# A change to a kernel

A Trainium2 kernel in raw Bass. Each change is traced through the code before it is run; then its result is given, and at the end why.

## The inputs

The reference program's inputs, by name, type and shape:

~~~text
x: float32 [8, 112, 256]
ctx_1024: float32 [8, 375, 256]
mask_Bx1xS2_ik0: int32 [8, 1, 375]
L0_attn_in_proj_w: float32 [1024, 256]
L0_attn_conv_w: float32 [512, 1, 4]
L0_attn_conv_b: float32 [512]
L0_attn_x_proj_w: float32 [96, 512]
L0_attn_dt_head_w: float32 [512, 64]
L0_attn_dt_head_b: float32 [512]
L0_attn_out_proj_w: float32 [256, 512]
L0_attn_D: float32 [512]
L0_xattn_Wq: float32 [256, 256]
L0_xattn_bq: float32 [256]
L0_xattn_Wk: float32 [256, 256]
L0_xattn_bk: float32 [256]
L0_xattn_Wv: float32 [256, 256]
L0_xattn_bv: float32 [256]
L0_xattn_Wo: float32 [256, 256]
L0_xattn_bo: float32 [256]
L0_ffn_gate_w: float32 [8, 256]
L0_ffn_shared_gate: float32 [512, 256]
L0_ffn_shared_up: float32 [512, 256]
L0_ffn_shared_down: float32 [256, 512]
L0_ffn_r_gate: float32 [8, 512, 256]
L0_ffn_r_up: float32 [8, 512, 256]
L0_ffn_r_down: float32 [8, 256, 512]
~~~

## The kernel

This version passes the check below. Parts that the changes do not touch are left out, as marked.

~~~python
import numpy as np
import concourse.bass as bass
from concourse import mybir
from contextlib import ExitStack
B, L, DM = 8, 112, 256
DI, N, R, W = 512, 16, 64, 4
S2 = 375
H, DK = 16, 16
F, E = 512, 8
P = 128
C = DI // P
MC = DM // P
T = B * L
HT = T // 2
HL = L // 2
# ... lines 16 to 21 stand in the diff
ARENA = 21500
TURN = 8
LEAD = 2
# ... lines 25 to 28 left out
I32 = mybir.dt.int32
ALU = mybir.AluOpType
ACT = mybir.ActivationFunctionType
AX = mybir.AxisListType
def spread(ap, axis, n):
    a = ap.unsqueeze(axis)
    shape = list(a.shape)
    shape[axis] = n
    return a.broadcast_to(shape)
def decoder_kernel(nc, io, out):
    with ExitStack() as ctx:
        def sb(name, shape, dt=F32):
            return ctx.enter_context(nc.sbuf_tensor(name, shape, dt))
        def sem(name):
            return ctx.enter_context(nc.semaphore(name))
        bank = [ctx.enter_context(nc.psum_tensor(f"bank{i}", [P, 512], F32)) for i in range(8)]
        ident = sb("ident", [P, P])
        neg_ident = sb("neg_ident", [P, P])
        ones = sb("ones", [P, P])
# ... lines 48 to 58 left out
        step_gain = sb("step_gain", [P, L])
        conv_w = sb("conv_w", [P, C, W])
        vecs = sb("vecs", [P, 3, C])
# ... lines 62 to 72 stand in the diff
        def field(n):
            at_rec[0] += n
            return slice(at_rec[0] - n, at_rec[0])
        MASKS = N
# ... lines 77 to 83 stand in the diff
        ks_all = arena[:, 0:L * BN].rearrange("p (t n) -> p t n", t=L)
        m_g = sb("m_g", [P, C, N + 1, B])
        m_b = sb("m_b", [P, C, P])
        s_b = sb("s_b", [P, C, P])
        outer = sb("outer", [P, C, BN])
# ... lines 89 to 109 left out
        at = [0]
        def take(n):
            at[0] += n
            assert at[0] <= ARENA, at[0]
            return arena[:, at[0] - n:at[0]]
# ... lines 115 to 123 left out
        k_sq = take(L * B).rearrange("p (t b) -> p t b", b=B)
        ks_t = take(P)[0:L, :]
        kd_row = y_a[:, 0:LP].rearrange("p t c b -> p (t c b)")[:, 0:L * N].rearrange("p (t n) -> p t n", n=N)
        sp_a = x_in.rearrange("p c t b -> p (c t b)")[:, 0:HL * C * B]
        sp_e = x_in.rearrange("p c t b -> p (c t b)")[:, HL * C * B:2 * HL * C * B]
# ... lines 129 to 140 stand in the diff
        at[0] = 0
        y_g = take(C * T).rearrange("p (c b t) -> p c b t", c=C, b=B)
        prob_t = [y_g.rearrange("p c b t -> p (c b t)")[:, i * KC * 4 * L:(i + 1) * KC * 4 * L]
# ... lines 144 to 151 stand in the diff
        row_max = [take(P) for _ in range(2)]
        o_raw = take(4 * L).rearrange("p (g q) -> p g q", g=4)
        assert at[0] <= L * BN
        rec_flat = rec[:, :, :].rearrange("p t f -> p (t f)")
        k_t = [rec_flat[:, i * 4 * S2:(i + 1) * 4 * S2].rearrange("p (g s) -> p g s", g=4) for i in range(2)]
        v_at, v_n = 2 * 4 * S2, KC * H * 32
        v_t = [rec_flat[:, v_at + i * v_n:v_at + (i + 1) * v_n].rearrange("p (k h e) -> p k h e", k=KC, h=H) for i in range(2)]
        mask_f = rec_flat[:, v_at + 2 * v_n:v_at + 2 * v_n + S2]
        q_s = eps_a[:, :, :, :].rearrange("p t c b -> p (t c b)").rearrange("p (g t) -> p g t", g=4)
        mask_i = [sb(f"mask_i{i}", [P, S2], I32) for i in range(2)]
# ... lines 162 to 185 stand in the diff
        conv_ready, conv_step, x_ready = sem("conv_ready"), sem("conv_step"), sem("x_ready")
        lo_ready, lo_moved = sem("lo_ready"), sem("lo_moved")
        kq_ready, kq_moved = sem("kq_ready"), sem("kq_moved")
        dt_ready, sp_act, sp_dve = sem("dt_ready"), sem("sp_act"), sem("sp_dve")
        tab, row_done, row_moved = sem("tab"), sem("row_done"), sem("row_moved")
        kt_ready, kt_moved, sq_ready, sq_moved = sem("kt_ready"), sem("kt_moved"), sem("sq_ready"), sem("sq_moved")
        base_ready, err_ready, g_ready, y_saved = sem("base_ready"), sem("err_ready"), sem("g_ready"), sem("y_saved")
        e_copied, a_ready, mgm_ready = sem("e_copied"), sem("a_ready"), sem("mgm_ready")
        mg_ready, ur_ready, v_ready = sem("mg_ready"), sem("ur_ready"), sem("v_ready")
        trace1_ready, gram1_ready, spread_ready = sem("trace1_ready"), sem("gram1_ready"), sem("spread_ready")
        trace_ready, gram_ready, bd_ready = sem("trace_ready"), sem("gram_ready"), sem("bd_ready")
# ... lines 197 to 202 left out
        now_ready, ma0_ready = sem("now_ready"), sem("ma0_ready")
        att_in, ctx_in = sem("att_in"), [sem("ctx_in0"), sem("ctx_in1")]
        y_step, yb_half, yb_ready, proj_ready, qb_ready = sem("y_step"), sem("yb_half"), sem("yb_ready"), sem("proj_ready"), sem("qb_ready")
        h1_ready, h2_ready, ln, std_ready, x1_ready = sem("h1_ready"), sem("h2_ready"), sem("ln"), sem("std_ready"), sem("x1_ready")
        x1b_ready, x1t_ready, x1t_moved, x1t_copied = sem("x1b_ready"), sem("x1t_ready"), sem("x1t_moved"), sem("x1t_copied")
        kp_ready, kp_moved, vp_ready, vp_moved = sem("kp_ready"), sem("kp_moved"), sem("vp_ready"), sem("vp_moved")
        qp_ready, q_moved, q_copied, msk = sem("qp_ready"), sem("q_moved"), sem("q_copied"), sem("msk")
        qbd_ready, sc_ready, max_ready, mxt_ready = sem("qbd_ready"), sem("sc_ready"), sem("max_ready"), sem("mxt_ready")
        qa_ready, qmx_ready, st_ready, exp_ready = sem("qa_ready"), sem("qmx_ready"), sem("st_ready"), sem("exp_ready")
        pv_ready, o_copied, ot_ready, inv_ready, att_ready = sem("pv_ready"), sem("o_copied"), sem("ot_ready"), sem("inv_ready"), sem("att_ready")
        cleared = sem("cleared")
# ... lines 214 to 231 stand in the diff
                sp.dma_start(dst[:, :], io[name]).then_inc(const_in, 16)
            sp.dma_start(block_mask[:, :, :], io["c_bmask"]).then_inc(const_in, 16)
            sp.dma_start(pick[:, :], io["c_pick"]).then_inc(const_in, 16)
            sp.dma_start(spread_u[:, :], io["c_spread"]).then_inc(const_in, 16)
            sp.dma_start(tile_mask[:, :], io["c_tile"]).then_inc(const_in, 16)
            sp.dma_start(xt, io["xt"]).then_inc(pre_in, 16)
            sp.dma_start(w_in, io["w_in"]).then_inc(pre_in, 16)
            sp.dma_start(conv_w[:, :, :], io["conv_w"]).then_inc(const_in, 16)
            sp.dma_start(vecs[:, :, :], io["vecs"]).then_inc(const_in, 16)
            sp.dma_start(w_dt_lo, io["w_lo"]).then_inc(const_in, 16)
            sp.dma_start(w_k, io["w_k"]).then_inc(const_in, 16)
            sp.dma_start(w_q, io["w_q"]).then_inc(const_in, 16)
            sp.dma_start(w_dt, io["w_dt"]).then_inc(const_in, 16)
            sp.dma_start(w_out[:, :, :], io["w_out"]).then_inc(const_in, 16)
            sp.dma_start(bias_qk[:, :, :], io["bias_qk"]).then_inc(const_in, 16)
            sp.dma_start(bias_rows[:, :, :], io["bias_rows"]).then_inc(const_in, 16)
            sp.wait_ge(kt_moved, 1)
            sp.dma_start(ks_dram, ks_t).then_inc(k_out, 16)
            sp.wait_ge(k_out, 16)
            sp.wait_ge(sp_dve, 2 * 6)
            sp.wait_ge(row_moved, 4)
            sp.wait_ge(sq_moved, 2)
            for q in range(4):
# ... lines 255 to 272 stand in the diff
            sp.wait_ge(y_out, 16 * B)
        @block.tensor
        def _(pe):
            mm = nc.tensor.matmul
# ... lines 277 to 353 left out
            zeros = m_b[:, :, :].rearrange("p c n -> p (c n)")
# ... lines 355 to 451 left out
            def batch(b, par, loads, first=False, last=False):
                nxt = b + 1
                for g in range(4):
# ... lines 455 to 475 left out
                    if last:
                        pe.wait_ge(qa_ready, LEAD + b * 4 + (g + 1))
                    else:
                        pe.wait_ge(kp_moved, LEAD + nxt * 4 + (g + 1))
                    if g < 3:
                        turn_max(b, g + 1)
# ... lines 482 to 488 stand in the diff
            for k in range(KC):
                v_project(0, 0, k, bank[1 + k])
            pe.wait_ge(yb_ready, 1)
            pe.wait_ge(yb_half, 2)
# ... lines 493 to 499 left out
            def turn_rows(src, ready, done, first_bank):
                for b in range(B):
                    if ready is not None:
                        pe.wait_ge(ready, b + 1)
                    for m in range(MC):
                        last = nc.tensor.transpose(bank[first_bank + 2 * m + b // 4][:, (b % 4) * L:(b % 4 + 1) * L],
                                                   src[0:L, b, m * P:(m + 1) * P], ident[0:L, 0:L])
                    last.then_inc(done, 1)
# ... lines 508 to 537 left out
            turn_rows(x2, x2_ready, x2t_ready, 0)
            pe.wait_ge(x2t_moved, 2)
            pe.wait_ge(x2t_copied, 2)
            for b in range(B):
                for m in range(MC):
# ... lines 543 to 584 stand in the diff
            dve.wait_ge(const_in, 16 * 19)
            v.memset(x_in[:, :, 0:W - 1, :], 0.0).then_inc(zeroed, 1)
            v.memset(x_a[:, L:LP], 0.0).then_inc(zeroed, 1)
            v.memset(kq[:, L:LP, 0:B], 0.0).then_inc(zeroed, 1)
            v.memset(kq[:, 0:2, B:2 * B], 0.0).then_inc(zeroed, 1)
            v.memset(rec[:, L - 1, F_NEXT.start:F_TINY.start], 0.0).then_inc(zeroed, 1)
            v.memset(m_g[:, :, :, :], 0.0).then_inc(zeroed, 1)
            v.memset(m_b[:, :, :], 0.0).then_inc(zeroed, 1)
            v.memset(s_b[:, :, :], 0.0).then_inc(zeroed, 1)
# ... lines 594 to 600 left out
            for c in range(C):
# ... lines 602 to 610 left out
                for w in range(W):
                    win = x_in[:, c, w:w + L, :].rearrange("p t b -> p (t b)")
                    if w == 0:
                        ins = v.tensor_scalar(acc_c, win, conv_w[:, c, 0:1], None, ALU.mult)
                    else:
                        dve.wait_ge(conv_step, c * W + w)
                        ins = v.scalar_tensor_tensor(acc_c, win, conv_w[:, c, w:w + 1], acc_c, ALU.mult, ALU.add)
# ... lines 618 to 754 left out
            def layer_norm(src, src_ready, rows_per, dst, n, done):
                for b in range(B):
                    dve.wait_ge(src_ready, b // rows_per + 1)
                    v.bn_stats(stat[0:L, 6 * b:6 * b + 6], src[0:L, b, :]).then_inc(ln, 1)
                for b in range(B):
                    dve.wait_ge(ln, n * 17 + b + 1)
                    v.bn_aggr(mean_var[:, b, :], stat[0:L, 6 * b:6 * b + 6]).then_inc(ln, 1)
                dve.wait_ge(std_ready, n + 1)
                v.reciprocal(stat[0:L, 160:168], stat[0:L, 64:72]).then_inc(ln, 1)
                dve.wait_ge(ln, n * 17 + 17)
                for b in range(B):
                    v.tensor_scalar(dst[0:L, b, :], src[0:L, b, :], mean_var[:, b, 0:1], stat[0:L, 160 + b:161 + b],
                                    ALU.subtract, ALU.mult).then_inc(done, 1)
# ... lines 768 to 825 left out
            for c in range(C):
                v.scalar_tensor_tensor(y_g[:, c], x_a[:, 0:L, c, :].rearrange("p t b -> p b t"), vecs[:, 2, c:c + 1],
                                       y_a[:, 2:LP, c, :].rearrange("p t b -> p b t"), ALU.mult, ALU.add).then_inc(y_step, 1)
            dve.wait_ge(y_step, C)
            for c in range(2, C):
                ins = v.tensor_tensor(y_g[:, c], y_g[:, c], z_a[:, :, c, :].rearrange("p t b -> p b t"), ALU.mult)
            ins.then_inc(yb_ready, 1)
            v.tensor_scalar(q_bias, bias_qk[:, 0, :], DK ** -0.5, None, ALU.mult).then_inc(qb_ready, 1)
            dve.wait_ge(cleared, 4)
            prepare_mask(0, 0, 1)
            for g in range(4):
# ... lines 837 to 843 stand in the diff
                                xb[0:L, 2 * j:2 * j + 2, :], ALU.add).then_inc(h1_ready, 1)
            layer_norm(h1, h1_ready, 2, x1, 0, x1_ready)
            for hf in range(2):
                dve.wait_ge(x1t_ready, 4 * hf + 4)
                v.tensor_copy(x1t[:, 1, hf * HT:(hf + 1) * HT], bank[6 + hf][:, 0:HT]).then_inc(x1t_moved, 1)
            dve.wait_ge(qb_ready, 1)
            for hf in range(2):
                for g in range(2, 4):
                    dve.wait_ge(qp_ready, 4 * hf + g + 1)
                    v.tensor_scalar(q_s[:, g, hf * HT:(hf + 1) * HT], bank[4 * hf + g][:, 0:HT], DK ** -0.5,
                                    q_bias[:, g:g + 1], ALU.mult, ALU.add).then_inc(q_moved, 1)
# ... lines 855 to 864 left out
            def move_turned(dst, ready, moved):
                for hf in range(2):
                    dve.wait_ge(ready, 4 * hf + 4)
                    v.tensor_copy(dst[:, 1, hf * HT:(hf + 1) * HT], bank[2 + hf][:, 0:HT]).then_inc(moved, 1)
# ... lines 869 to 878 left out
            v.tensor_reduce(top_logit[0:L, :], logits, AX.X, ALU.max).then_inc(top, 1)
            dve.wait_ge(top, 1)
            v.tensor_tensor(lg[0:L], logits, spread(top_logit[0:L, :], 2, E), ALU.is_equal).then_inc(top, 1)
            dve.wait_ge(top, 2)
            v.tensor_tensor(lg[0:L], lg[0:L], spread(tie_rank[0:L, :], 1, B), ALU.mult).then_inc(top, 1)
            dve.wait_ge(top, 3)
# ... lines 885 to 918 stand in the diff
            act.wait_ge(const_in, 16 * 19)
            for c in range(C):
                act.wait_ge(conv_step, (c + 1) * W)
                a(x_a[:, 0:L, c, :], conv[:, c % 2, :].rearrange("p (t b) -> p t b", b=B), ACT.Silu,
                  bias=vecs[:, 0, c:c + 1]).then_inc(x_ready, 1)
            for n in range(2 * C):
                c, hf = n // 2, n % 2
                act.wait_ge(xz_ready, 2 * C + n + 1)
                a(z_a[:, hf * HL:(hf + 1) * HL, c, :], bank[n % 4][:, 0:HT].rearrange("p (t b) -> p t b", b=B),
                  ACT.Silu).then_inc(z_done, 1)
# ... lines 929 to 962 left out
            def move_turned(dst, ready, moved, first_bank):
                for hf in range(2):
                    act.wait_ge(ready, 4 * hf + 4)
                    nc.scalar.copy(dst[:, 0, hf * HT:(hf + 1) * HT], bank[first_bank + hf][:, 0:HT]).then_inc(moved, 1)
# ... lines 967 to 982 left out
            for hf in range(2):
                for g in range(2):
                    act.wait_ge(qp_ready, 4 * hf + g + 1)
                    a(q_s[:, g, hf * HT:(hf + 1) * HT], bank[4 * hf + g][:, 0:HT], ACT.Identity,
                      bias=q_bias[:, g:g + 1], scale=DK ** -0.5).then_inc(q_copied, 1)
            batch(0, first=True)
            with act.Fori(1, B) as b:
                batch(b)
            copy_values(B - 1)
            move_turned(at_t, att_t_ready, att_copied, 0)
            deviation(1)
# ... lines 994 to 1008 stand in the diff
            pool.wait_ge(zeroed, 12)
            pool.wait_ge(ks_in, 64)
            pool.wait_ge(row_moved, 4)
            pool.wait_ge(tab, 8)
            with pool.Fori(0, L // 2) as i:
                for par in range(2):
# ... lines 1015 to 1017 left out
                    nc.gpsimd.tensor_copy(now[par][:, 0:REC], rec[:, bass.ds(t, 1), :].rearrange("p o f -> p (o f)")).then_inc(now_ready, 1)
# ... lines 1019 to 1027 left out
                    nc.gpsimd.tensor_tensor(flat_m, flat_m, outer[:, 1:C, :], ALU.add).then_inc(ma_ready, 1)
# ... lines 1029 to 1031 left out
                nc.gpsimd.memset(v_t[par][:, :, :, DK:], 1.0).then_inc(cleared, 1)
                nc.gpsimd.memset(row_max[par], 0.0).then_inc(cleared, 1)
            for c in range(2):
# ... lines 1035 to 1045 stand in the diff
                nc.gpsimd.tensor_tensor(q_bd[g % 2], spread(q_s[:, g, bass.ds(b * L, L)], 1, 4),
                                        spread(head_rows, 2, L), ALU.mult).then_inc(qbd_ready, 1)
            def q_max_blocks(b, g, fresh=False):
                pool.wait_ge(qa_ready, LEAD + b * 4 + (g + 1))
                if not fresh:
                    pool.wait_ge(st_ready, LEAD + b * 4 * KC + KC * (g - 1))
# ... lines 1052 to 1068 left out
            nc.gpsimd.tensor_tensor(xb[0:L], x1[0:L], spread(bias_rows[0:L, 1, :], 1, B), ALU.add).then_inc(x1b_ready, 1)
            q_max_blocks(0, 0, fresh=True)
            batch(0, first=True)
# ... lines 1072 to 1088 stand in the diff
    small = np.zeros((P, 64), f)
    small[:, 0:8] = (p[:, None] % B == np.arange(B))
    small[:, 8:12] = (p[:, None] // 32 == np.arange(4))
    small[:, 16:32] = (p[:, None] // B == np.arange(N))
    small[:, 32:48] = NS_A * small[:, 16:32]
    mask_row, max_row = p % 32 == DK, p % 32 == DK + 1
    small[:, 48] = np.where(mask_row, NEG, np.where(max_row, 0.0, 1.0))
# ... lines 1096 to 1101 stand in the diff
    row_of = 32 * (np.arange(C * B) // B) + np.arange(C * B) % B
    pick = np.concatenate([p[:, None] == row_of, p[:, None] == row_of + B], 1).astype(f)
    return {
        "c_ident": np.eye(P, dtype=f), "c_neg": -np.eye(P, dtype=f), "c_ones": np.ones((P, P), f),
# ... lines 1106 to 1111 stand in the diff
    return w.reshape(-1, n, w.shape[-1]).transpose(1, 0, 2)
def _pad_heads(w):
# ... lines 1114 to 1119 stand in the diff
    i = {k.replace("L0_", ""): np.asarray(a) for k, a in inputs.items()}
    x = i["x"]
    xp = i["attn_x_proj_w"]
    bq, bk = _pad_heads(i["xattn_bq"]), _pad_heads(i["xattn_bk"])
    bq.reshape(H, 32)[:, DK] = DK ** 0.5
    bk.reshape(H, 32)[:, DK] = 1.0
    bk.reshape(H, 32)[:, DK + 1] = 1.0
    arrays = {
# ... lines 1128 to 1139 left out
        "wq": _chunks(_pad_heads(i["xattn_Wq"]).T),
        "wk": _chunks(_pad_heads(i["xattn_Wk"]).T),
        "wv": _chunks(i["xattn_Wv"].T),
        "wo": _chunks(i["xattn_Wo"].T),
# ... lines 1144 to 1152 stand in the diff
    sent, io = {}, {}
    for name, a in arrays.items():
        a = np.ascontiguousarray(a)
        sent[f"in_{name}"] = a
        io[name] = nc.dram_tensor(f"in_{name}", a.shape, mybir.dt.from_np(a.dtype), kind="ExternalInput").ap()
# ... lines 1158 to 1161 left out
~~~

## The check

Each version is built for the chip and then run in the instruction-level simulator with its race detector on. The run must end, and the outputs must be finite and agree with the reference within bounds. A version can fail by a data race, a semaphore race, a deadlock, NaN or inf, wrong values, a read of memory that it has not written, or a refusal by the build. The simulator fills memory that was never written with NaN and refuses most reads of bytes that still belong to an earlier tile. The race detector takes semaphore waits and drains, with what follows from them, as order. Queue order serves between TensorE's matmuls and transposes, except in the row-tile case below; on another engine it does not order a compute instruction's write after an earlier compute instruction's read, whatever the distance. It also counts as data races, when nothing orders them, two engines on one PSUM bank and 32-partition quadrant, reads included; two matmuls from different row tiles of one tiling mode into one bank and quadrant; and two Pool instructions in which different Q7 cores both read or both write the same 16 partitions, the cores being counted from each operand's start partition. A wait on an engine's compute instruction covers its earlier compute instructions. Most reads of SBUF or PSUM bytes last written under another tensor's name are refused, padding included.

## Change 1, to the kernel above

~~~diff
--- before.py
+++ after.py
@@ -16,6 +16,8 @@
 BN = B * N
 KC = 3
 KW = S2 // KC
+NT = (T + E * (P - 1)) // P
+EW = MC * 2 * F + C * DM
 LP = L + 2
 BETA = 0.9
 NS_A, NS_B, NS_C = 3.4445, -4.775, 2.0315
@@ -62,11 +64,21 @@
         bias_qk = sb("bias_qk", [P, 2, 4])
         bias_rows = sb("bias_rows", [P, 2, DM])
         w_out = sb("w_out", [P, C, DM])
-        x_a = sb("x_a", [P, LP, C, B])
-        z_a = sb("z_a", [P, L, C, B])
-        eps_a = sb("eps_a", [P, L, C, B])
-        y_a = sb("y_a", [P, LP, C, B])
-        kq = sb("kq", [P, LP, 2 * B])
+        tables = sb("tables", [P, E * EW])
+        t_at = [0]
+        def table(t, *dims):
+            n = int(np.prod(dims))
+            t_at[0] += t * n
+            flat = tables[:, t_at[0] - t * n:t_at[0]]
+            if len(dims) == 2:
+                return flat.rearrange("p (t c b) -> p t c b", t=t, c=dims[0])
+            return flat.rearrange("p (t n) -> p t n", t=t)
+        y_a = table(LP, C, B)
+        x_a = table(LP, C, B)
+        z_a = table(L, C, B)
+        kq = table(LP, 2 * B)
+        assert t_at[0] >= E // 2 * EW
+        eps_a = table(L, C, B)
         k_col = sb("k_col", [P, L])
         ks_col = sb("ks_col", [P, L])
         at_rec = [0]
@@ -77,7 +89,8 @@
         F_COL, F_TRACE, F_ROW, F_NEXT = field(1), field(N + 1), field(N), field(N)
         F_AK, F_TINY, F_KQ = field(1), field(1), field(2 * B)
         REC = at_rec[0]
-        rec = sb("rec", [P, L, REC])
+        rec = table(L, REC)
+        assert t_at[0] <= E * EW
         now_all = [sb(f"now{i}", [P, MASKS + REC + 2 * B]) for i in range(2)]
         now = [x[:, MASKS:] for x in now_all]
         arena = sb("arena", [P, ARENA])
@@ -129,12 +142,13 @@
         sp_u = xt.rearrange("p m t -> p (m t)")[:, 0:HL * C * B]
         sp_l = w_in.rearrange("p m t -> p (m t)")[:, 0:HL * C * B]
         at[0] = L * BN
+        wo = take(MC * DM).rearrange("p (m e) -> p m e", m=MC)
+        w_gate = take(MC * E).rearrange("p (m e) -> p m e", m=MC)
+        xb = take(B * DM).rearrange("p (b d) -> p b d", b=B)
+        shared_at = at[0]
         wq = take(MC * 512).rearrange("p (m e) -> p m e", m=MC)
         wk = take(MC * 512).rearrange("p (m e) -> p m e", m=MC)
         wv = take(MC * DM).rearrange("p (m e) -> p m e", m=MC)
-        wo = take(MC * DM).rearrange("p (m e) -> p m e", m=MC)
-        w_gate = take(MC * E).rearrange("p (m e) -> p m e", m=MC)
-        xb = take(B * DM).rearrange("p (b d) -> p b d", b=B)
         ctx_t = [take(MC * S2).rearrange("p (m s) -> p m s", m=MC) for _ in range(2)]
         stat = take(168)
         row_inv = take(H)
@@ -144,8 +158,9 @@
                   .rearrange("p (k q) -> p k q", k=KC) for i in range(2)]
         x1t = take(MC * T).rearrange("p (m t) -> p m t", m=MC)
         x1 = take(B * DM).rearrange("p (b d) -> p b d", b=B)
+        att = take(B * DM).rearrange("p (b d) -> p b d", b=B)
         h1 = take(B * DM).rearrange("p (b d) -> p b d", b=B)
-        att = take(B * DM).rearrange("p (b d) -> p b d", b=B)
+        hid_at = at[0] - B * DM
         q_bd = [take(4 * L).rearrange("p (h q) -> p h q", h=4) for _ in range(2)]
         q_mx = [take(4 * L).rearrange("p (h q) -> p h q", h=4) for _ in range(2)]
         q_aug = [take(L) for _ in range(2)]
@@ -162,24 +177,39 @@
         q_bias = small[:, 60:64]
         x2 = xb
         at_t = x1t
-        x2t = q_s[:, 0:MC, :]
+        x2t = arena[:, 0:MC * T].rearrange("p (m t) -> p m t", m=MC)
         xs = att
         acc = x1
         lg, top_logit, top_rank = stat[:, 96:160].rearrange("p (b e) -> p b e", b=B), stat[:, 80:88], stat[:, 88:96]
         score = stat[:, 72:80]
         onehot = sb("onehot", [P, B, E])
-        xst = rec_flat[:, 0:MC * T].rearrange("p (m t) -> p m t", m=MC)
-        hid = rec_flat[:, MC * T:MC * T + C * T].rearrange("p (c t) -> p c t", c=C)
-        gate = arena[:, 0:2 * HT].rearrange("p (u t) -> p u t", u=2)
-        z_flat = z_a[:, :, :, :].rearrange("p t c b -> p (t c b)")
-        wg = z_flat[:, 0:MC * F].rearrange("p (m f) -> p m f", m=MC)
-        wu = z_flat[:, MC * F:2 * MC * F].rearrange("p (m f) -> p m f", m=MC)
-        wd = y_a[:, 0:2 * C * DM // (C * B)].rearrange("p t c b -> p (t c b)").rearrange("p (s c d) -> p s c d", s=2, c=C)
-        wg2 = x_a[:, 0:32].rearrange("p t c b -> p (t c b)").rearrange("p (m f) -> p m f", m=MC)
-        wu2 = x_a[:, 32:64].rearrange("p t c b -> p (t c b)").rearrange("p (m f) -> p m f", m=MC)
-        wg_s, wu_s = [wg, wg2], [wu, wu2]
-        fin = x_a[:, 64:72].rearrange("p t c b -> p (t c b)")
-        stat3 = x_a[:, 80:82].rearrange("p t c b -> p (t c b)")
+        shared = arena[:, shared_at:shared_at + EW]
+        wg = shared[:, 0:MC * F].rearrange("p (m f) -> p m f", m=MC)
+        wu = shared[:, MC * F:2 * MC * F].rearrange("p (m f) -> p m f", m=MC)
+        wd = shared[:, 2 * MC * F:EW].rearrange("p (c d) -> p c d", c=C)
+        hid = arena[:, hid_at:hid_at + C * T].rearrange("p (c t) -> p c t", c=C)
+        gate = arena[:, MC * T:MC * T + 2 * HT].rearrange("p (u t) -> p u t", u=2)
+        w_r = tables[:, :].rearrange("p (e w f) -> p e w f", e=E, f=F)
+        rows_in = [arena[:, MC * T + 2 * HT + i * DM:MC * T + 2 * HT + (i + 1) * DM] for i in range(2)]
+        x1t_flat = x1t.rearrange("p m t -> p (m t)")
+        rows_t = [x1t_flat[:, i * DM:(i + 1) * DM] for i in range(2)]
+        hid_t = [x1t_flat[:, 2 * DM + i * F:2 * DM + (i + 1) * F] for i in range(2)]
+        silu_r = [m_b[:, :, :].rearrange("p c n -> p (c n)"), s_b[:, :, :].rearrange("p c n -> p (c n)")]
+        hid_r = [outer[:, :, :].rearrange("p c n -> p (c n)"), w_out[:, 0:2, :].rearrange("p c n -> p (c n)")]
+        y_r = [w_out[:, 2, :], w_out[:, 3, :]]
+        route_c = sb("route_c", [P, 96])
+        before_e, tile_start, tile_no = route_c[:, 0:64], route_c[:, 64:72], route_c[:, 72:72 + NT]
+        earlier = sb("earlier", [P, L])
+        route = arena[:, hid_at + C * T:hid_at + C * T + 512]
+        r_tot, r_pre, r_pos = route[:, 0:64], route[:, 64:128], route[:, 128:192]
+        r_cmp, r_tri = route[:, 192:256], route[:, 256:320]
+        r_end_cmp = route[:, 320:320 + NT * E]
+        r_cnt, r_tiles, r_base, r_end, r_slot = (route[:, 432 + 8 * i:440 + 8 * i] for i in range(5))
+        r_tile = route[:, 472:472 + NT]
+        slot_i = sb("slot_i", [P, B], I32)
+        expert_i = sb("expert_i", [P, NT], I32)
+        rows_dram = nc.dram_tensor("rows_dram", [NT * P, DM], F32, kind="Internal").ap()
+        out_dram = nc.dram_tensor("out_dram", [NT * P, DM], F32, kind="Internal").ap()
         const_in, pre_in, k_out, ks_in = sem("const_in"), sem("pre_in"), sem("k_out"), sem("ks_in")
         zeroed = sem("zeroed")
         xz_ready, x_moved, z_done = sem("xz_ready"), sem("x_moved"), sem("z_done")
@@ -214,18 +244,23 @@
         att_t_ready, att_moved, att_copied = sem("att_t_ready"), sem("att_moved"), sem("att_copied")
         wo_ready, x2_ready, x2t_ready, x2t_moved, x2t_copied = sem("wo_ready"), sem("x2_ready"), sem("x2t_ready"), sem("x2t_moved"), sem("x2t_copied")
         lg_ready, top, score_ready, xs_ready = sem("lg_ready"), sem("top"), sem("score_ready"), sem("xs_ready")
-        xst_ready, xst_moved, xst_copied = sem("xst_ready"), sem("xst_moved"), sem("xst_copied")
-        ffn_in = [sem("ffn_in0"), sem("ffn_in1")]
+        shared_in, routed_in, rows_zero, rows_out = sem("shared_in"), sem("routed_in"), sem("rows_zero"), sem("rows_out")
+        count_ready, route_step, route_ready = sem("count_ready"), sem("route_step"), sem("route_ready")
         gate_ready, up_ready, silu_ready, hid_ready = sem("gate_ready"), sem("up_ready"), sem("silu_ready"), sem("hid_ready")
-        down_ready, acc_ready, ln3, std3_ready = sem("down_ready"), sem("acc_ready"), sem("ln3"), sem("std3_ready")
-        y_ready, y_out, fin_free = sem("y_ready"), sem("y_out"), sem("fin_free")
+        down_ready, acc_ready = sem("down_ready"), sem("acc_ready")
+        rows_in_ready = [sem("rows_in0"), sem("rows_in1")]
+        turned, turned_moved, rg_ready, ru_ready = sem("turned"), sem("turned_moved"), sem("rg_ready"), sem("ru_ready")
+        rsilu_ready, rhid_ready, rht_ready, rht_moved = sem("rsilu_ready"), sem("rhid_ready"), sem("rht_ready"), sem("rht_moved")
+        ry_ready, ry_moved, tile_out, back_in = sem("ry_ready"), sem("ry_moved"), [sem("tile_out0"), sem("tile_out1")], sem("back_in")
+        sum_ready, y_ready, y_out = sem("sum_ready"), sem("y_ready"), sem("y_out")
         block = ctx.enter_context(nc.Block())
         @block.sync
         def _(sp):
             for s in (mb_ready, wbd_ready, pbd_ready, sb_ready, y_saved, w_ready, ma0_ready,
                       kp_ready, kp_moved, vp_ready, vp_moved, msk, qbd_ready, sc_ready, max_ready, mxt_ready,
                       qa_ready, qmx_ready, st_ready, exp_ready, pv_ready, o_copied, ot_ready, inv_ready, att_ready,
-                      down_ready, fin_free, hid_ready, acc_ready):
+                      turned, turned_moved, rsilu_ready, rhid_ready, rht_ready, rht_moved, ry_ready, ry_moved,
+                      rg_ready, ru_ready):
                 sp.sem_inc(s, LEAD)
             for dst, name in ((ident, "c_ident"), (neg_ident, "c_neg"), (ones, "c_ones"),
                               (block_ones, "c_block"), (small, "c_small"), (step_gain, "c_gain")):
@@ -255,18 +290,33 @@
                 n = L // 4
                 sp.dma_start(ks_all[:, q * n:(q + 1) * n, :],
                              ks_dram[q * n:(q + 1) * n, :].partition_broadcast(P)).then_inc(ks_in, 16)
+            sp.dma_start(route_c[:, :], io["c_route"]).then_inc(att_in, 16)
+            sp.dma_start(earlier[:, :], io["c_earlier"]).then_inc(att_in, 16)
+            sp.dma_start(rows_dram, io["c_zero"]).then_inc(rows_zero, 16)
             for dst, name in ((wq, "wq"), (wk, "wk"), (wv, "wv"), (wo, "wo"), (w_gate, "w_gate")):
                 sp.dma_start(dst, io[name]).then_inc(att_in, 16)
             sp.dma_start(xb[0:L], io["x"].rearrange("b t d -> t b d")).then_inc(att_in, 16)
             for b in range(2):
                 sp.dma_start(ctx_t[b], io["ctx_t"][b]).then_inc(ctx_in[b], 16)
                 sp.dma_start(mask_i[b][:, :], io["mask"][b].partition_broadcast(P)).then_inc(ctx_in[b], 16)
+            sp.wait_ge(yb_half, 2)
+            sp.wait_ge(yb_ready, 1)
+            for e in range(E // 2):
+                sp.dma_start(tables[:, e * EW:(e + 1) * EW], io["w_r"][e]).then_inc(routed_in, 16)
             for b in range(2, B):
                 sp.wait_ge(kp_ready, LEAD + (b - 1) * 4)
                 sp.wait_ge(vp_ready, LEAD + (b - 1) * KC)
                 sp.wait_ge(msk, LEAD + (b - 1) * 3)
                 sp.dma_start(ctx_t[b % 2], io["ctx_t"][b]).then_inc(ctx_in[b % 2], 16)
                 sp.dma_start(mask_i[b % 2][:, :], io["mask"][b].partition_broadcast(P)).then_inc(ctx_in[b % 2], 16)
+            sp.wait_ge(kp_ready, LEAD + B * 4)
+            sp.wait_ge(vp_ready, LEAD + B * KC)
+            sp.dma_start(shared, io["w_shared"]).then_inc(shared_in, 16)
+            sp.wait_ge(pv_ready, LEAD + B * 4)
+            sp.wait_ge(qa_ready, LEAD + B * 4)
+            sp.wait_ge(qbd_ready, LEAD + B * 4)
+            for e in range(E // 2, E):
+                sp.dma_start(tables[:, e * EW:(e + 1) * EW], io["w_r"][e]).then_inc(routed_in, 16)
             for b in range(B):
                 sp.wait_ge(y_ready, b + 1)
                 sp.dma_start(out[b], h1[0:L, b, :]).then_inc(y_out, 16)
@@ -482,7 +532,7 @@
                     elif not last:
                         turn_max(nxt, 0)
             pe.wait_ge(y_saved, LEAD + LP)
-            pe.wait_ge(att_in, 16 * 6)
+            pe.wait_ge(att_in, 16 * 8)
             pe.wait_ge(ctx_in[0], 32)
             for g in range(4):
                 k_project(0, 0, g, bank[4 + g])
@@ -543,42 +593,82 @@
                     last = mm(bank[4][0:L, b * E:(b + 1) * E], x2t[:, m, b * L:(b + 1) * L], w_gate[:, m, :],
                               start=(m == 0), stop=(m == MC - 1))
             last.then_inc(lg_ready, 1)
-            turn_rows(xs, xs_ready, xst_ready, 0)
-            def expert(n, s, src):
-                for f in range(C):
-                    for hf in range(2):
-                        k = f * 2 + hf
-                        if k < 2:
-                            pe.wait_ge(hid_ready, LEAD + n * 8 + 0)
-                        else:
-                            pe.wait_ge(hid_ready, LEAD + n * 8 + (k - 1))
+            pe.wait_ge(top, 5)
+            one_hot = onehot[0:L].rearrange("p b e -> p (b e)")
+            mm(bank[5][0:L, 0:B * E], earlier[0:L, :], one_hot, start=True, stop=True).then_inc(count_ready, 1)
+            mm(bank[6][:, 0:B * E], ones[0:L, :], one_hot, start=True, stop=True).then_inc(count_ready, 1)
+            pe.wait_ge(shared_in, 16)
+            for f in range(C):
+                for hf in range(2):
+                    k = f * 2 + hf
+                    if k >= 2:
+                        pe.wait_ge(hid_ready, k - 1)
+                    for weights, to, ready in ((wg, bank[k % 2], gate_ready), (wu, bank[2 + k % 2], up_ready)):
                         for m in range(MC):
-                            last = mm(bank[k % 2][:, 0:HT], wg_s[s][:, m, f * P:(f + 1) * P],
-                                      src[:, m, hf * HT:(hf + 1) * HT], start=(m == 0), stop=(m == MC - 1))
-                        last.then_inc(gate_ready, 1)
-                        for m in range(MC):
-                            last = mm(bank[2 + k % 2][:, 0:HT], wu_s[s][:, m, f * P:(f + 1) * P],
-                                      src[:, m, hf * HT:(hf + 1) * HT], start=(m == 0), stop=(m == MC - 1))
-                        last.then_inc(up_ready, 1)
-                pe.wait_ge(hid_ready, LEAD + n * 8 + 8)
-                for b in range(B):
-                    if b < 2:
-                        pe.wait_ge(acc_ready, LEAD + n * 8 + 0)
-                    else:
-                        pe.wait_ge(acc_ready, LEAD + n * 8 + (b - 1))
-                    for c in range(C):
-                        last = mm(bank[4 + b % 2][0:L, 0:DM], hid[:, c, b * L:(b + 1) * L], wd[:, s, c, :],
-                                  start=(c == 0), stop=(c == C - 1))
-                    last.then_inc(down_ready, 1)
-            pe.wait_ge(xst_moved, 2)
-            pe.wait_ge(xst_copied, 2)
-            pe.wait_ge(ffn_in[0], 48)
-            expert(0, 0, x2t)
-            with pe.Fori(0, E // 2) as i:
-                pe.wait_ge(ffn_in[1], (i + 1) * 48)
-                expert(i * 2 + 1, 1, xst)
-                pe.wait_ge(ffn_in[0], (i + 2) * 48)
-                expert(i * 2 + 2, 0, xst)
+                            last = mm(to[:, 0:HT], weights[:, m, f * P:(f + 1) * P],
+                                      x2t[:, m, hf * HT:(hf + 1) * HT], start=(m == 0), stop=(m == MC - 1))
+                        last.then_inc(ready, 1)
+            pe.wait_ge(route_ready, 1)
+            for b in range(B):
+                if b == 0:
+                    pe.wait_ge(hid_ready, 7)
+                if b == B // 2 - 1:
+                    pe.wait_ge(hid_ready, 8)
+                if b >= 2:
+                    pe.wait_ge(acc_ready, b - 1)
+                for c in range(C):
+                    last = mm(bank[4 + b % 2][0:L, 0:DM], hid[:, c, b * L:(b + 1) * L], wd[:, c, :],
+                              start=(c == 0), stop=(c == C - 1))
+                last.then_inc(down_ready, 1)
+            def turn_in(par, j, loads):
+                pe.wait_ge(rows_in_ready[par], 16 * loads)
+                pe.wait_ge(turned_moved, LEAD + j)
+                for m in range(MC):
+                    last = nc.tensor.transpose(bank[7][:, m * P:(m + 1) * P], rows_in[par][:, m * P:(m + 1) * P], ident[:, :])
+                last.then_inc(turned, 1)
+            def gate_up(par, j):
+                pe.wait_ge(turned_moved, LEAD + j + 1)
+                pe.wait_ge(rhid_ready, LEAD + j - 1)
+                e = pe.value_load(expert_i[0:1, bass.ds(j, 1)], min_val=0, max_val=E - 1)
+                for first_w, to, ready in ((0, bank[par], rg_ready), (MC, bank[2 + par], ru_ready)):
+                    for m in range(MC):
+                        last = mm(to[:, :], rows_t[par][:, m * P:(m + 1) * P],
+                                  w_r[:, bass.ds(e, 1), first_w + m, :].rearrange("p o f -> p (o f)"),
+                                  start=(m == 0), stop=(m == MC - 1))
+                    last.then_inc(ready, 1)
+            def turn_hidden(par, j):
+                pe.wait_ge(rhid_ready, LEAD + j + 1)
+                pe.wait_ge(rht_moved, LEAD + j)
+                for c in range(C):
+                    last = nc.tensor.transpose(bank[4][:, c * P:(c + 1) * P], hid_r[par][:, c * P:(c + 1) * P], ident[:, :])
+                last.then_inc(rht_ready, 1)
+            def down(par, j):
+                pe.wait_ge(rht_moved, LEAD + j + 1)
+                pe.wait_ge(ry_moved, LEAD + j - 1)
+                e = pe.value_load(expert_i[0:1, bass.ds(j, 1)], min_val=0, max_val=E - 1)
+                for c in range(C):
+                    last = mm(bank[5 + par][:, 0:DM], hid_t[par][:, c * P:(c + 1) * P],
+                              w_r[:, bass.ds(e, 1), 2 * MC + c // 2, (c % 2) * DM:(c % 2 + 1) * DM].rearrange("p o f -> p (o f)"),
+                              start=(c == 0), stop=(c == C - 1))
+                last.then_inc(ry_ready, 1)
+            def tile(par, j, loads):
+                gate_up(par, j)
+                turn_hidden(1 - par, j - 1)
+                turn_in(1 - par, j + 1, loads)
+                down(1 - par, j - 1)
+            pe.wait_ge(acc_ready, B)
+            turn_in(0, 0, 1)
+            pe.wait_ge(routed_in, 16 * E)
+            gate_up(0, 0)
+            turn_in(1, 1, 1)
+            with pe.Fori(0, NT // 2 - 1) as i:
+                tile(1, i * 2 + 1, i + 2)
+                tile(0, i * 2 + 2, i + 2)
+            gate_up(1, NT - 1)
+            turn_hidden(0, NT - 2)
+            down(0, NT - 2)
+            turn_hidden(1, NT - 1)
+            down(1, NT - 1)
         @block.vector
         def _(dve):
             v = nc.vector
@@ -837,7 +927,7 @@
                 move_k(0, 0, g, bank[4 + g])
             for k in range(KC):
                 move_v(0, 0, k, bank[1 + k])
-            dve.wait_ge(att_in, 16 * 6)
+            dve.wait_ge(att_in, 16 * 8)
             for j in range(B // 2):
                 dve.wait_ge(proj_ready, 2 * j + 2)
                 v.tensor_tensor(h1[0:L, 2 * j:2 * j + 2, :], bank[j][0:L, :].rearrange("p (b d) -> p b d", b=2),
@@ -885,34 +975,59 @@
             v.tensor_reduce(top_rank[0:L, :], lg[0:L], AX.X, ALU.max).then_inc(top, 1)
             dve.wait_ge(top, 4)
             v.tensor_tensor(onehot[0:L], lg[0:L], spread(top_rank[0:L, :], 2, E), ALU.is_equal).then_inc(top, 1)
-            dve.wait_ge(score_ready, 1)
+            def by(ap, n=B):
+                return ap.rearrange("p (b e) -> p b e", b=n)
+            step = [0]
+            def after(ins):
+                ins.then_inc(route_step, 1)
+                step[0] += 1
+                dve.wait_ge(route_step, step[0])
+            dve.wait_ge(count_ready, 2)
+            after(v.tensor_copy(r_tot, bank[6][:, 0:B * E]))
+            v.tensor_reduce(r_cnt, by(r_tot).rearrange("p b e -> p e b"), AX.X, ALU.add).then_inc(route_step, 1)
+            v.memset(r_pre[:, 0:E], 0.0).then_inc(route_step, 1)
+            step[0] += 2
+            dve.wait_ge(route_step, step[0])
+            after(v.tensor_tensor(by(r_cmp, E), spread(r_cnt, 2, E), spread(tile_start, 1, E), ALU.is_gt))
+            after(v.tensor_reduce(r_tiles, by(r_cmp, E), AX.X, ALU.add))
+            after(v.tensor_tensor(by(r_tri, E), spread(r_tiles, 1, E), by(before_e, E), ALU.mult))
+            after(v.tensor_reduce(r_base, by(r_tri, E), AX.X, ALU.add))
+            for b in range(1, B):
+                after(v.tensor_tensor(r_pre[:, b * E:(b + 1) * E], r_pre[:, (b - 1) * E:b * E], r_tot[:, (b - 1) * E:b * E], ALU.add))
+            after(v.scalar_tensor_tensor(by(r_pre), spread(r_base, 1, B), float(P), by(r_pre), ALU.mult, ALU.add))
+            after(v.tensor_tensor(r_pos[0:L, :], bank[5][0:L, 0:B * E], r_pre[0:L, :], ALU.add))
+            after(v.tensor_tensor(by(r_pos)[0:L], by(r_pos)[0:L], onehot[0:L], ALU.mult))
+            after(v.tensor_reduce(r_slot[0:L, :], by(r_pos)[0:L], AX.X, ALU.add))
+            v.tensor_copy(slot_i[0:L, :], r_slot[0:L, :]).then_inc(route_ready, 1)
+            after(v.tensor_tensor(r_end, r_base, r_tiles, ALU.add))
+            after(v.tensor_tensor(by(r_end_cmp, NT), spread(r_end, 1, NT), spread(tile_no, 2, E), ALU.is_le))
+            after(v.tensor_reduce(r_tile, by(r_end_cmp, NT), AX.X, ALU.add))
+            after(v.tensor_scalar(r_tile, r_tile, float(E - 1), None, ALU.min))
+            v.tensor_copy(expert_i[:, :], r_tile).then_inc(route_ready, 1)
+            for k in range(8):
+                f, hf = k // 2, k % 2
+                dve.wait_ge(up_ready, k + 1)
+                dve.wait_ge(silu_ready, k + 1)
+                v.tensor_tensor(hid[:, f, hf * HT:(hf + 1) * HT], bank[2 + k % 2][:, 0:HT], gate[:, k % 2, :],
+                                ALU.mult).then_inc(hid_ready, 1)
             for b in range(B):
-                v.tensor_scalar(xs[0:L, b, :], x2[0:L, b, :], score[0:L, b:b + 1], None, ALU.mult).then_inc(xs_ready, 1)
-            move_turned(xst, xst_ready, xst_moved)
-            def expert(n, shared):
-                for k in range(8):
-                    f, hf = k // 2, k % 2
-                    dve.wait_ge(up_ready, n * 8 + (k + 1))
-                    dve.wait_ge(silu_ready, n * 8 + (k + 1))
-                    if k == 0:
-                        dve.wait_ge(down_ready, LEAD + n * 8)
-                    v.tensor_tensor(hid[:, f, hf * HT:(hf + 1) * HT], bank[2 + k % 2][:, 0:HT], gate[:, k % 2, :],
-                                    ALU.mult).then_inc(hid_ready, 1)
-                for b in range(B):
-                    dve.wait_ge(down_ready, LEAD + n * 8 + (b + 1))
-                    if shared:
-                        ins = v.tensor_tensor(acc[0:L, b, :], bank[4 + b % 2][0:L, 0:DM], x2[0:L, b, :], ALU.add)
-                    else:
-                        dve.wait_ge(acc_ready, LEAD + n * 8 - (7 - b))
-                        ins = v.scalar_tensor_tensor(acc[0:L, b, :], bank[4 + b % 2][0:L, 0:DM],
-                                                     onehot[0:L, b, bass.ds(n - 1, 1)], acc[0:L, b, :], ALU.mult, ALU.add)
-                    ins.then_inc(acc_ready, 1)
-            dve.wait_ge(top, 5)
-            expert(0, True)
-            with dve.Fori(1, E + 1) as n:
-                expert(n, False)
-            dve.wait_ge(acc_ready, LEAD + 9 * 8)
-            layer_norm(acc, x2_ready, 1, h1, 2, y_ready)
+                dve.wait_ge(down_ready, b + 1)
+                v.tensor_tensor(acc[0:L, b, :], bank[4 + b % 2][0:L, 0:DM], x2[0:L, b, :], ALU.add).then_inc(acc_ready, 1)
+            def routed_tile(par, j):
+                dve.wait_ge(ru_ready, LEAD + j + 1)
+                dve.wait_ge(rsilu_ready, LEAD + j + 1)
+                dve.wait_ge(rht_ready, LEAD + j - 1)
+                v.tensor_tensor(hid_r[par], bank[2 + par][:, :], silu_r[par], ALU.mult).then_inc(rhid_ready, 1)
+                dve.wait_ge(rht_ready, LEAD + j + 1)
+                dve.wait_ge(ry_ready, LEAD + j - 1)
+                v.tensor_copy(hid_t[par], bank[4][:, :]).then_inc(rht_moved, 1)
+            with dve.Fori(0, NT // 2) as i:
+                routed_tile(0, i * 2)
+                routed_tile(1, i * 2 + 1)
+            for b in range(B):
+                dve.wait_ge(back_in, 16 * (b + 1))
+                v.tensor_tensor(acc[0:L, b, :], acc[0:L, b, :], att[0:L, b, :], ALU.add).then_inc(sum_ready, 1)
+            layer_norm(acc, sum_ready, 1, h1, 2, y_ready)
         @block.scalar
         def _(act):
             a = nc.scalar.activation
@@ -994,15 +1109,47 @@
             move_turned(x2t, x2t_ready, x2t_copied, 0)
             act.wait_ge(top, 1)
             a(score[0:L, :], top_logit[0:L, :], ACT.Sigmoid).then_inc(score_ready, 1)
-            move_turned(xst, xst_ready, xst_copied, 0)
-            with act.Fori(0, E + 1) as n:
-                for k in range(8):
-                    act.wait_ge(gate_ready, n * 8 + (k + 1))
-                    if k >= 2:
-                        act.wait_ge(hid_ready, LEAD + n * 8 + (k - 1))
-                    else:
-                        act.wait_ge(hid_ready, LEAD + n * 8)
-                    a(gate[:, k % 2, :], bank[k % 2][:, 0:HT], ACT.Silu).then_inc(silu_ready, 1)
+            act.wait_ge(x2_ready, B)
+            act.wait_ge(score_ready, 1)
+            for b in range(B):
+                a(xs[0:L, b, :], x2[0:L, b, :], ACT.Copy, scale=score[0:L, b:b + 1]).then_inc(xs_ready, 1)
+            for k in range(8):
+                act.wait_ge(gate_ready, k + 1)
+                if k >= 2:
+                    act.wait_ge(hid_ready, k - 1)
+                a(gate[:, k % 2, :], bank[k % 2][:, 0:HT], ACT.Silu).then_inc(silu_ready, 1)
+            def move_rows(par, j):
+                act.wait_ge(turned, LEAD + j + 1)
+                act.wait_ge(ru_ready, LEAD + j - 1)
+                nc.scalar.copy(rows_t[par], bank[7][:, 0:DM]).then_inc(turned_moved, 1)
+            def silu_rows(par, j):
+                act.wait_ge(rg_ready, LEAD + j + 1)
+                act.wait_ge(rhid_ready, LEAD + j - 1)
+                a(silu_r[par], bank[par][:, :], ACT.Silu).then_inc(rsilu_ready, 1)
+            def move_out(par, j, stored):
+                act.wait_ge(ry_ready, LEAD + j + 1)
+                if stored is not None:
+                    act.wait_ge(tile_out[par], 16 * stored)
+                nc.scalar.copy(y_r[par], bank[5 + par][:, 0:DM]).then_inc(ry_moved, 1)
+            move_rows(0, 0)
+            silu_rows(0, 0)
+            move_rows(1, 1)
+            silu_rows(1, 1)
+            move_rows(0, 2)
+            move_out(0, 0, None)
+            silu_rows(0, 2)
+            move_rows(1, 3)
+            move_out(1, 1, None)
+            with act.Fori(1, NT // 2 - 1) as i:
+                silu_rows(1, i * 2 + 1)
+                move_rows(0, i * 2 + 2)
+                move_out(0, i * 2, i)
+                silu_rows(0, i * 2 + 2)
+                move_rows(1, i * 2 + 3)
+                move_out(1, i * 2 + 1, i)
+            silu_rows(1, NT - 1)
+            move_out(0, NT - 2, NT // 2 - 1)
+            move_out(1, NT - 1, NT // 2 - 1)
             deviation(2)
         @block.gpsimd
         def _(pool):
@@ -1035,11 +1182,6 @@
                 pool.wait_ge(y_step, c + 1)
                 nc.gpsimd.tensor_tensor(y_g[:, c], y_g[:, c], z_a[:, :, c, :].rearrange("p t b -> p b t"),
                                         ALU.mult).then_inc(yb_half, 1)
-            pool.wait_ge(yb_half, 2)
-            pool.wait_ge(yb_ready, 1)
-            pool.dma_start(wg_s[0], io["w_g"][0]).then_inc(ffn_in[0], 16)
-            pool.dma_start(wu_s[0], io["w_u"][0]).then_inc(ffn_in[0], 16)
-            pool.dma_start(wd[:, 0], io["w_d"][0]).then_inc(ffn_in[0], 16)
             def q_blocks(b, g, fresh=False):
                 if not fresh:
                     pool.wait_ge(sc_ready, LEAD + b * H + 4 * (g - 1))
@@ -1072,17 +1214,34 @@
             with pool.Fori(1, B - 1) as b:
                 batch(b)
             batch(B - 1, last=True)
-            with pool.Fori(0, E // 2) as i:
-                for u in range(2):
-                    s = (1 + u) % 2
-                    if u == 0:
-                        pool.wait_ge(down_ready, LEAD + i * 2 * B)
-                    else:
-                        pool.wait_ge(down_ready, LEAD + (i * 2 + 1) * B)
-                    e = i * 2 + (1 + u)
-                    pool.dma_start(wg_s[s], io["w_g"][bass.ds(e, 1)].rearrange("o p m f -> (o p) m f")).then_inc(ffn_in[s], 16)
-                    pool.dma_start(wu_s[s], io["w_u"][bass.ds(e, 1)].rearrange("o p m f -> (o p) m f")).then_inc(ffn_in[s], 16)
-                    pool.dma_start(wd[:, s], io["w_d"][bass.ds(e, 1)].rearrange("o p c d -> (o p) c d")).then_inc(ffn_in[s], 16)
+            pool.wait_ge(rows_zero, 16)
+            pool.wait_ge(route_ready, 1)
+            for b in range(B):
+                pool.wait_ge(xs_ready, b + 1)
+                pool.indirect_dma_start(rows_dram, bass.IndirectOffsetOnAxis(ap=slot_i[0:L, b:b + 1], axis=0),
+                                        xs[0:L, b, :], None).then_inc(rows_out, 16)
+            pool.wait_ge(rows_out, 16 * B)
+            def load_rows(par, j):
+                pool.dma_start(rows_in[par], rows_dram[bass.ds(j * P, P), :]).then_inc(rows_in_ready[par], 16)
+            def store_rows(par, j):
+                pool.wait_ge(ry_moved, LEAD + j + 1)
+                pool.dma_start(out_dram[bass.ds(j * P, P), :], y_r[par]).then_inc(tile_out[par], 16)
+            load_rows(0, 0)
+            load_rows(1, 1)
+            with pool.Fori(0, NT // 2 - 1) as i:
+                pool.wait_ge(turned, LEAD + i * 2 + 1)
+                load_rows(0, i * 2 + 2)
+                pool.wait_ge(turned, LEAD + i * 2 + 2)
+                load_rows(1, i * 2 + 3)
+                store_rows(0, i * 2)
+                store_rows(1, i * 2 + 1)
+            store_rows(0, NT - 2)
+            store_rows(1, NT - 1)
+            for par in range(2):
+                pool.wait_ge(tile_out[par], 16 * (NT // 2))
+            for b in range(B):
+                pool.indirect_dma_start(att[0:L, b, :], None, out_dram,
+                                        bass.IndirectOffsetOnAxis(ap=slot_i[0:L, b:b + 1], axis=0)).then_inc(back_in, 16)
 def _constants():
     f = np.float32
     p = np.arange(P)
@@ -1096,6 +1255,10 @@
     small[:, 49] = np.where(mask_row, -NEG, np.where(max_row, 1.0, 0.0))
     small[:, 50] = EPS
     small[:, 52:60] = E - np.arange(E)
+    route = np.zeros((P, 96), f)
+    route[:, 0:64] = (np.arange(E)[None, :] < np.arange(E)[:, None]).reshape(-1)
+    route[:, 64:72] = P * np.arange(E)
+    route[:, 72:72 + NT] = np.arange(NT)
     gain = np.float64(BETA) ** -np.arange(L)
     block = (p[:, None] % B == p[None, :] % B).astype(f)
     used = p[:, None] % 32 < B
@@ -1106,6 +1269,7 @@
         "c_block": block, "c_small": small, "c_bmask": block.reshape(P, N, B),
         "c_pick": pick, "c_spread": (used & (p[:, None] % 32 == p[None, :] % B)).astype(f),
         "c_tile": (used & (p[:, None] % 32 == np.arange(B))).astype(f),
+        "c_route": route, "c_earlier": (p[:, None] < np.arange(L)).astype(f), "c_zero": np.zeros((NT * P, DM), f),
         "c_gain": np.broadcast_to(gain, (P, L)).astype(f),
     }
 def _chunks(w, n=P):
@@ -1114,6 +1278,8 @@
     out = np.zeros((H, 32) + w.shape[1:], w.dtype)
     out[:, :DK] = w.reshape((H, DK) + w.shape[1:])
     return out.reshape((H * 32,) + w.shape[1:])
+def _expert(gate, up, down):
+    return np.concatenate([_chunks(w.T).reshape(P, -1) for w in (gate, up, down)], axis=1)
 def kernel(**inputs):
     import concourse.bacc as bacc
     from concourse.bass_utils import run_bass_kernel_spmd as run
@@ -1144,9 +1310,8 @@
         "w_gate": _chunks(i["ffn_gate_w"].T),
         "ctx_t": i["ctx_1024"].transpose(0, 2, 1).reshape(B, MC, P, S2).transpose(0, 2, 1, 3),
         "mask": i["mask_Bx1xS2_ik0"].reshape(B, S2),
-        "w_g": np.stack([_chunks(w.T) for w in [i["ffn_shared_gate"], *i["ffn_r_gate"]]]),
-        "w_u": np.stack([_chunks(w.T) for w in [i["ffn_shared_up"], *i["ffn_r_up"]]]),
-        "w_d": np.stack([_chunks(w.T) for w in [i["ffn_shared_down"], *i["ffn_r_down"]]]),
+        "w_shared": _expert(i["ffn_shared_gate"], i["ffn_shared_up"], i["ffn_shared_down"]),
+        "w_r": np.stack([_expert(*w) for w in zip(i["ffn_r_gate"], i["ffn_r_up"], i["ffn_r_down"])]),
         **_constants(),
     }
     nc = bacc.Bacc("TRN2", target_bir_lowering=False, num_devices=1)
~~~

### Trace

1. The diff, hunk by hunk.
 - Constants: `NT` = (896+1016)//128 = 14, `EW` = 2048+1024 = 3072.
 - `tables` replaces `x_a`, `z_a`, `eps_a`, `y_a`, `kq` and `rec`; the arena is reordered.
 - New views: `x2t`, `shared`, `hid`, `gate`, `rows_in`, `rows_t`, `hid_t`, `silu_r`, `hid_r`, `y_r`, `route`. New tensors: `route_c`, `earlier`, `slot_i`, `expert_i`, plus two DRAM tensors.
 - Semaphores: 8 out, 23 in; the `LEAD` list is edited.
 - SP: routing constants, weight loads in two halves, shared weights; the `att_in` waits of PE and DVE become 16*8.
 - PE, DVE, ACT and Pool: dense experts become one shared expert plus 14 routed tiles on banks 0-7, with an indirect scatter and gather.
 - Host: packed weights and `c_route`, `c_earlier`, `c_zero`.

2. `tables` offsets in floats: `y_a` 0-3648, `x_a` to 7296, `z_a` to 10880, `kq` to 12704, `eps_a` to 16288. `REC` = 1+17+16+16+1+1+16 = 68, so `rec` ends at 23904, under 24576. The assertion 12704 >= 12288 holds. Growth is 672 floats plus about 920 bytes, roughly 3.6 KB. The full SBUF sum needs left-out tensors, so it stays open.

3. Is the first weight half loaded over live data? It covers `y_a`, `x_a`, `z_a` and most of `kq`. SP waits `yb_half` 2 and `yb_ready` 1, the ends of the Pool and DVE products that read `z_a`; DVE's `y_step` wait covers the reads of `x_a` and `y_a`. The readers of `kq` are left out. The second half covers `q_s`, `k_t`, `v_t`; SP waits for all of `pv_ready`, `qa_ready`, `qbd_ready`. These close the printed readers.

4. Arena: `wo` 14336, `w_gate` 14848, `xb` 14864, `shared_at` 16912. `shared` ends at 19984, inside `ctx_t[0]` (19472-20222). SP waits `kp_ready` LEAD+32 and `vp_ready` LEAD+24, PE's last reads of `wk`, `wv` and context; `wq` was read earlier on PE. `stat` at 20972 is clear. Low part: `x1t` 3584, `x1` 5376, `att` 7424, `h1` 9472 = `hid_at`. `hid` ends at 13056, where `route` starts, ending at 13568. `x2t` 0-1792, `gate` to 2688, `rows_in` to 3200: no live overlap among them.

5. `att_in` now has eight loads: `route_c`, `earlier`, five weights and `xb`. That matches 16*8.

6. Routing arithmetic. `r_cmp` counts starts 128*i below the count, giving the ceiling. `r_base` sums the tiles of earlier experts, and `r_pre` adds counts of earlier batches. `earlier` holds p < t, so bank 5 gives the rank within a batch. Slots are unique and at most 14 tiles are used, since the sum of ceilings is at most 14. `r_end_cmp` yields the expert of a tile, clipped to 7. Each dependent DVE operation is behind `after`; the double step goes from 1 to 3 and waits 3. Does PE read `expert_i` too early, having waited only `route_ready` 1? It later waits `acc_ready` 8, which DVE increments after the `expert_i` copy. Closed.

7. Shared expert. k = 0 and 1 need no wait: banks 0-3 were released by `x2t_moved` and `x2t_copied`. k = 2 waits `hid_ready` 1, and k = 7 waits 6. Down b = 0 waits `hid_ready` 7 (f = 3, first half); b = 3 waits 8. Banks 4 and 5 are free through `top` 5 and `route_ready` 1. Closed.

8. Routed tiles on PE. First: `turn_in(0,0,1)`, `gate_up(0,0)`, `turn_in(1,1,1)`. Trip i = 0: `tile(1,1,2)` turns row 2 on load 2 of slot 0, and `tile(0,2,2)` turns row 3 on load 2 of slot 1. Trip 5 turns row 13 and the tail runs 12 and 13. `gate_up` at j waits `rhid_ready` LEAD+j-1, so hidden j-2 has consumed banks `par` and `2 + par`. `turn_hidden` waits `rht_moved` for bank 4, `down` waits `ry_moved` for bank 5+par, `turn_in` waits `turned_moved` for bank 7.

9. Does a wait of LEAD-1 = 1 at j = 0 invite two different increments? SP adds 2 at the start; in `gate_up(0,0)` the DVE increment of `rhid_ready` follows PE's own later `ru_ready`. Only SP's addition can satisfy it. Closed.

10. Cycle check. ACT takes rows 0, silu 0, rows 1, silu 1, rows 2, out 0, silu 2, rows 3, out 1. PE's order supplies each: gate 0, turn 1, gate 1, hidden 0, turn 2, down 0, gate 2, hidden 1, turn 3, down 1. Pool loads 2i+2 and 2i+3 before storing 2i and 2i+1, so turn 2i+3 is never behind a store of down 2i+1. ACT waits `tile_out[par]` 16*i before output 2i; the store of 2i-2 is store i of that slot. No cycle.

11. Weight indexing: `w_r` has 6 blocks of 512 per expert; gate 0-1, up 2-3, down `2 * MC + c // 2` with a 256 offset. It matches `_expert`. Operands are SBUF inputs with PSUM outputs of at most 512 columns; DVE takes at most one PSUM input.

12. Are several DMAs counted on one semaphore elsewhere? `routed_in` is waited only at its full 128, `rows_out` only at 16*B. `rows_in_ready` and `tile_out` are split by slot, and each slot's next DMA follows consumption or completion of the last. All close.

13. The gather: Pool issues eight
 `nc.gpsimd.indirect_dma_start(att[0:L, b, :], None, out_dram, ...).then_inc(back_in, 16)`
 with no wait between them. DVE runs
 `dve.wait_ge(back_in, 16 * (b + 1))`
 and reads `att[0:L, b, :]`. At b = 0 the wait is 16 while up to eight DMAs are in flight, 128 increments in all. Which increments fill the 16? The Trainium skill's page "DMA: Bandwidth & Descriptors" states that a DMA's increment comes piecewise from up to 16 engines, and that with two DMAs in flight on one semaphore an intermediate threshold may pass before the earlier one has landed. It also states that two DMAs through the same engine are not ordered, and that nothing orders DMAs across the 16 engines. So being issued from the same Pool queue does not close this.

14. Does anything else hold b = 0's read? DVE's preceding waits concern `ry_ready` and `rht_ready`, before the gather. Only b = 7, at 128, is a complete count. Waits 16 through 112 can each be met by increments of different DMAs. The same gap leaves `att` unordered against its read, but the ambiguous wait comes before that read.

15. Remaining places. `out_dram` is written over all 1792 rows before the gather, through both `tile_out` waits of 112. `acc` is covered by PE's `acc_ready` 8 and the later `ru_ready`. `h1` is rewritten after `down_ready` 8, so `hid` is free. The scatter's zero fill is behind `rows_zero`, so padding rows are finite.

16. Weighing: routing, banks, loops and most semaphores close. The SBUF total and hidden readers of `kq` are undetermined. The clear fault is the partial counting of eight concurrent gathers on `back_in`, present on every schedule as an ambiguous wait. A semaphore race is the forecast; a data race on `att` would follow from it. The doubt left is whether the detector orders increments of one Pool DMA queue.

Verdict before the run: it fails with a semaphore race (chance of passing: 31 in 100).

### Result

The version failed with a semaphore race.

~~~text
SemaphoreRace: DVE (I-3020) waits for semaphore $241 back_in >= 16, which can be met by Pool (I-3772) (incremented it to 16) and also by Pool (I-3793) (incremented it to 128): on hardware the wait may pass after either.
~~~

## Trying a fix

Step 13 found this fault: DVE's I-3020 is its `back_in` wait for 16 at `b = 0`, while Pool's I-3772 and I-3793, reaching 16 and 128, belong to gathers issued without waits between them. DVE must wait for the complete total before its first `att` read.

~~~diff
--- before.py
+++ after.py
@@ -1025,6 +1025,6 @@
                 routed_tile(0, i * 2)
                 routed_tile(1, i * 2 + 1)
+            dve.wait_ge(back_in, 16 * B)
             for b in range(B):
-                dve.wait_ge(back_in, 16 * (b + 1))
                 v.tensor_tensor(acc[0:L, b, :], acc[0:L, b, :], att[0:L, b, :], ALU.add).then_inc(sum_ready, 1)
             layer_norm(acc, sum_ready, 1, h1, 2, y_ready)
~~~

The eight gathers add 128 in all, so `16 * B` needs every increment and leaves none uncounted; it also orders all `att` writes before the sums. `rows_out` already uses this form. Pool does not wait for DVE after the gathers, so no cycle arises. The remaining risk is a fault hidden until now: wrong routed values, a data race among indirect transfers, or one in the final normalisation. The printed counts there close, which favours a pass. Chance of passing: 77 in 100.

The patched version passed the check.

The run confirms that the full count removes the race and that no second fault follows; the patched version was not run on a chip. The patch cures the fault but adds more order than needed: the sum for `b = 0` now waits for all eight gathers, so the overlap of early sums with later gathers is given up. The cause's "must wait for the complete total" is too strong: one semaphore per gather would also serve.

## Why change 1 failed

The deciding rule is in the Trainium skill's page "DMA: Bandwidth & Descriptors": a DMA's 16 is made of increments from engines that finish independently, so a threshold below the total in flight names no particular DMA. Before the change, no gather existed: routed sums read PSUM behind `down_ready`, and each `ffn_in` wait counted whole sets of three loads, 48. On the chip, DVE may add `att` rows that have not landed (not run).

The trace in hindsight. The forecast before the first run was right, and steps 13 and 14 decided it. Step 13 misquotes one name: the code has `pool.indirect_dma_start`, not `nc.gpsimd.indirect_dma_start`, which changes nothing in the argument. The result settles the closing doubt of step 16: issue from one Pool queue does not make the increments distinct. Steps 2 and 3 left the SBUF total and the readers of `kq` open; the build and the pass of the patched version close both for this check. The pass also bears out the values after the gather, which the failing run had not shown.

To carry over. Where a change issues several DMAs without waits between them on one semaphore, check each consumer's threshold against the total that can be in flight; a partial count names no particular DMA, even from one queue.
